# AdaLN transformer block: causal attention and top-two mixture-of-experts feed-forward

A Trainium2 kernel in raw Bass, and a series of changes to it. Each change is traced through the code, then its result is given.

`Queues` keeps one instruction list per engine, and `put` returns a token, a semaphore with its count, that later instructions name as a wait. Attention runs in windows `w` from -3 to 16, of which 0 to 15 take one group of four heads each, all cut into slots: TensorE writes scores into `PS`, ScalarE takes `Exp` into `PR`, TensorE accumulates values and row sums in `PO`, and ScalarE copies `PO` to `OS`. DMAs from SP move `OS` into `OP` and `LD`; a reciprocal of the row sums comes back through `LR` as `LP`, Pool scales `OP`, and `item_out` projects it and adds the result into `X`. `item_ln2` saves `X` to `X2` and normalizes it, after which tokens are routed and scattered to `XS`. Expert tiles are then multiplied with `W1` and `W2`, stored to `YS`, and gathered back with the routing weights and the residual.

## The inputs

The reference program's inputs, by name, type and shape:

~~~text
L0_attn_x: float32 [4, 1024, 256]
L0_attn_W_qkv: float32 [768, 256]
L0_attn_b_qkv: float32 [768]
L0_attn_W_o: float32 [256, 256]
L0_attn_b_o: float32 [256]
L0_ffn_gate_w: float32 [256, 8]
L0_ffn_w1: float32 [8, 256, 512]
L0_ffn_w2: float32 [8, 512, 256]
L0_c: float32 [4, 256]
L0_wmod: float32 [256, 1536]
~~~

## The kernel

This version passes the check below. Parts that the changes do not touch are left out, as marked.

~~~python
from contextlib import ExitStack
import concourse.bass as bass
from concourse import mybir
F32 = mybir.dt.float32
FR = mybir.dt.float32r
BF16 = mybir.dt.bfloat16
I32 = mybir.dt.int32
U32 = mybir.dt.uint32
ACT = mybir.ActivationFunctionType
ALU = mybir.AluOpType
AX = mybir.AxisListType
B, T, D, H = 4, 1024, 256, 16
NT = T // 128
E, FF = 8, 512
NG = 4 * B
NEG = -1.0e30
EPS = 1e-5
NW = 24
SEGS = ((0, 3), (3, 4))
NTILES = tuple(((b1 - b0) * T * 2 + E * 127) // 128 for b0, b1 in SEGS)
class Sem:
    def __init__(self, handle, step=1):
        self.h, self.n, self.step = handle, 0, step
class Queues:
    def __init__(self):
        self.q = {e: [] for e in ("sync", "gpsimd", "scalar", "vector", "tensor")}
    def put(self, eng, fn, waits=(), sig=None):
        if sig is not None:
            sig.n += sig.step
        self.q[eng].append((tuple(w for w in waits if w is not None), fn, sig))
        return None if sig is None else (sig, sig.n)
    def play(self, name, eng):
# ... lines 33 to 43 left out
def adaln_block(nc, x, wqkvT, b_qk, b_v, woT, b_o, gate_w, w1, w2, cT, wmod, iota, out):
    ctx = ExitStack()
    Q = Queues()
    def sem(name, step=1):
        return Sem(ctx.enter_context(nc.semaphore(name)), step)
    def sb(name, shape, dt=F32, c=None):
        return (c or ctx).enter_context(nc.sbuf_tensor(name, shape, dt))
    def ps(name, shape, c=None):
        return (c or ctx).enter_context(nc.psum_tensor(name, shape, F32))
    with ctx:
        ident = sb("ident", [128, 128])
        X = sb("X", [128, B * NT, D])
        GB = sb("GB", [128, B, D])
        MOD = sb("MOD", [128, 8, B])
        SBB = sb("SBB", [128, B, D])
        CBB = sb("CBB", [128, B, D])
        LG = sb("LG", [128, B * NT, E])
        V8 = sb("V8", [128, B * NT, 8])
        I8 = sb("I8", [128, B * NT, 8], U32)
        IF = sb("IF", [128, B * NT, 2])
        TW = sb("TW", [128, 2, B * NT])
        OH = sb("OH", [128, 2, B * NT, E], BF16)
        OM = sb("OM", [128, B * NT, E], BF16)
        CC = sb("CC", [128, 25, E])
        TI = sb("TI", [128, E], I32)
        TC = sb("TC", [128, E + 1])
        TF = sb("TF", [128, E])
        DS = sb("DS", [128, 2, B * NT], U32)
        TQ = sb("TQ", [1, 64])
        TE = sb("TE", [1, len(SEGS), 64], I32)
        IO = sb("IO", [128, 64])
        LOW = sb("LOW", [128, 128], BF16)
        ONE = sb("ONE", [128, 128], BF16)
        hT = sb("hT", [128, 2, T])
        XN = sb("XN", [128, 4, D])
        H2 = XN[:, 0:2, :].rearrange("p a (k n) -> p (a k) n", k=2)
        BNS = sb("BNS", [128, 2, 6])
        MV = sb("MV", [128, B * NT, 2])
        RS = sb("RS", [128, B * NT])
        RT = sb("RT", [128, B * NT])
        VE = sb("VE", [128, B * NT])
        GW = sb("GW", [128, 2, E])
        att = ExitStack()
        identb = sb("identb", [128, 128], BF16, att)
        MT = sb("MT", [128, 128], BF16, att)
        MK = sb("MK", [128, 512], BF16, att)
        W = sb("W", [128, 2, 768], F32, att)
        WO = sb("WO", [128, 2, D], F32, att)
        GA = sb("GA", [128, B, D], F32, att)
        BQ = sb("BQ", [128, 4], F32, att)
        BV = sb("BV", [128, D], F32, att)
        BO = sb("BO", [128, D], F32, att)
        CS = sb("CS", [128, 2, B], F32, att)
        CB = XN[:, 0, :].rearrange("p (k n) -> p k n", k=2)
        V = sb("V", [128, 2, NT, H, 17], F32, att)
        SF = sb("SF", [128, 2, 512], F32, att)
        SP = sb("SP", [128, 3, 2, T], BF16, att)
        QK = sb("QK", [128, 3, 4, 2, T], BF16, att)
        PR = sb("PR", [128, 5, 2, 512], F32, att)
        OS = sb("OS", [128, 2, T], F32, att)
        OP = sb("OP", [128, 2, T], F32, att)
        LP = sb("LP", [128, T], F32, att)
        JK = sb("JK", [128, 2, 512], BF16, att)
        MXA = sb("MXA", [128, 2, 4, 8], F32, att)
        MXF = sb("MXF", [128, 2, 4, 4], F32, att)
        CR = sb("CR", [128, 4, 8], F32, att)
        CP = sb("CP", [128, 3, 4, 8], BF16, att)
        CT = sb("CT", [96, 2, 128], BF16, att)
        LC = sb("LC", [128, 64], F32, att)
        TM = sb("TM", [128, 2, D], F32, att)
        GBO = TM[:, 0, :]
        WM = PR[:, 0:3, :, :].rearrange("p a b n -> p (a b n)").rearrange("p (k n) -> p k n", k=2)
# ... lines 116 to 119 left out
        XL = sb("XL", [128, 4, D], F32, ffn)
        XT = sb("XT", [128, 2, 2, 128], F32, ffn)
        HS = sb("HS", [128, 2, FF], F32, ffn)
        HT = sb("HT", [128, 2, 4, 128], F32, ffn)
        YO = sb("YO", [128, 4, D], F32, ffn)
        YG = sb("YG", [128, 3, 2, D], F32, ffn)
        XR = sb("XR", [128, 3, D], F32, ffn)
        AC = sb("AC", [128, 3, D], F32, ffn)
        ffn.close()
        PX = ps("PX", [128, 512])
        pat = ExitStack()
        PS = [ps(f"PS{i}", [128, 512], pat) for i in range(3)]
        PM = [ps(f"PM{i}", [128, 512], pat) for i in range(3)]
        PO = ps("PO", [128, 512], pat)
        pat.close()
        pff = ExitStack()
        PXT = ps("PXT", [128, 4, 128], pff)
        PH = [ps(f"PH{i}", [128, 512], pff) for i in range(2)]
        PHT = [ps(f"PHT{i}", [128, 4, 128], pff) for i in range(2)]
        PY = [ps(f"PY{i}", [128, 512], pff) for i in range(2)]
        pff.close()
        CD = nc.dram_tensor("CD", [NG, 96, 128], BF16).ap()
        SD = nc.dram_tensor("SD", [2 * B, 3, 2, 128, T], BF16).ap()
        LD = nc.dram_tensor("LD", [2 * B, 8, T], F32).ap()
        X2 = nc.dram_tensor("X2", [B, T, D], F32).ap()
        XS = [nc.dram_tensor(f"XS{i}", [128 * n, D], F32).ap() for i, n in enumerate(NTILES)]
        YS = [nc.dram_tensor(f"YS{i}", [128 * n, D], F32).ap() for i, n in enumerate(NTILES)]
        LR = nc.dram_tensor("LR", [2 * B, 8, T], F32).ap()
        s_ld = [sem(f"s_ld{i}", 16) for i in range(6)]
        s_x = [sem(f"s_x{i}", 16) for i in range(B)]
        s_rep = [sem(f"s_rep{i}", 16) for i in range(3)]
        s_c1 = sem("s_c1", 16)
        s_c2 = sem("s_c2", 16)
        s_od = [sem(f"s_od{i}", 16) for i in range(2)]
        s_sp = sem("s_sp", 16)
        s_l1 = sem("s_l1", 16)
        s_l2 = sem("s_l2", 16)
        s_out = [sem(f"s_out{i}", 16) for i in range(3)]
        s_w1 = sem("s_w1", 16)
        s_z = sem("s_z", 16)
        s_x2 = [sem(f"s_x2{i}", 16) for i in range(B)]
        s_sc = [sem(f"s_sc{i}", 16) for i in range(len(SEGS))]
        s_xl = [sem(f"s_xl{i}", 16) for i in range(4)]
        s_yst = [sem(f"s_yst{i}", 16) for i in range(4)]
        s_yg = [sem(f"s_yg{i}", 16) for i in range(3)]
        s_xr = [sem(f"s_xr{i}", 16) for i in range(3)]
        s_fx = sem("s_fx")
        s_fh = sem("s_fh")
        s_ft = sem("s_ft")
        s_fy = sem("s_fy")
        s_st = sem("s_st")
        s_m = sem("s_m")
        s_pv = sem("s_pv")
        s_px = sem("s_px")
        s_act = sem("s_act")
        s_dve = sem("s_dve")
        s_pool = sem("s_pool")
        def act(fn, waits=()):
            return Q.put("scalar", fn, waits, s_act)
        def dve(fn, waits=()):
            return Q.put("vector", fn, waits, s_dve)
        def pool(fn, waits=()):
            return Q.put("gpsimd", fn, (*waits, (s_pool, s_pool.n)), s_pool)
        def pe(fn, waits=(), sig=None):
            return Q.put("tensor", fn, waits, sig)
        def dma(out_, in_, waits, sig):
            return Q.put("sync", lambda e: e.dma_start(out_, in_), waits, sig)
        t_xl = [dma(X[:, 0:NT, :], x[0].rearrange("(t p) d -> p t d", p=128), (), s_x[0])]
# ... lines 188 to 233 left out
        def norm_tile_stats(n, waits):
            k = n % 2
            t = dve(lambda e: e.bn_stats(BNS[:, k, :], X[:, n, :]), (*waits, bns_t[k]))
            bns_t[k] = dve(lambda e: e.bn_aggr(MV[:, n, :], BNS[:, k, :]), (t,))
            return bns_t[k]
# ... lines 239 to 298 left out
            def tiles(half):
                def go():
                    for n in range(4 * half, 4 * half + 4):
                        st["xn"] = norm_tile(b, n, (st["stats"], st["xn_free"]))
                return go
            def tr(k, half):
                def go():
                    last_px[0] = turn(b, k, half, st["xn"], PX, last_px[0], 0, 2)
                    t_hT[b] = last_px[0]
                return go
            return [tiles(0), tr(0, 0), tr(1, 0), tiles(1), tr(0, 1), tr(1, 1)]
        def item_stats(b0, b1):
            def go():
                for n in range(b0 * NT, b1 * NT):
                    t = norm_tile_stats(n, (t_xl[n // NT],))
                    if b0 > 0 and n % 4 == 3:
                        yield 1
                st["stats"] = norm_rstd(b0 * NT, b1 * NT, t)
            return go
        def item_v(b, tp):
            def go():
                for j in range(2):
                    n = 2 * tp + j
                    for k in range(2):
                        t = pe(lambda e, n=n, j=j, k=k: e.matmul(
                            PX[:, j * 256:(j + 1) * 256], hT[:, k, n * 128:(n + 1) * 128], W[:, k, 512:768],
                            start=(k == 0), stop=(k == 1)), (t_hT[b], last_px[0], t_w),
                            s_px if (j, k) == (1, 1) else None)
                st["hT_v"] = t
                last_px[0] = dve(lambda e: e.tensor_tensor(
                    V[:, b % 2, 2 * tp:2 * tp + 2, :, 0:16],
                    PX[:, :].rearrange("p (t h d) -> p t h d", t=2, h=H),
                    BV[:, :].rearrange("p (h d) -> p h d", h=H).unsqueeze(1).broadcast_to([128, 2, H, 16]),
                    ALU.add), (t, v_free.get(b - 2)))
                t_v[b] = last_px[0]
            return go
        def item_qk(u, which, half):
            b, c = divmod(u, 2)
            def go():
                for k in range(2):
                    t = pe(lambda e, k=k: e.matmul(
                        PX[:, :], W[:, k, which * 256 + c * 128:which * 256 + (c + 1) * 128],
                        hT[:, k, half * 512:(half + 1) * 512], start=(k == 0), stop=(k == 1)),
                        (t_hT[b], last_px[0], t_w), s_px if k == 1 else None)
                st["hT_free"] = t
                sl = slice(half * 512, (half + 1) * 512)
                bias = BQ[:, 2 * which + c:2 * which + c + 1]
                f = sf_n[0] % 2
                sf_n[0] += 1
                free = t_spd.get(u - 1)
                q = SF[:, f, :]
                last_px[0] = t = act(lambda e: e.activation(q, PX[:, :], ACT.Identity, bias=bias), (t, sf_free[f]))
                for n in range(2):
                    yield 1
                    part = SP[:, n, which, sl]
                    rest = q if n == 0 else SP[:, 2, which, sl]
                    t = dve(lambda e, part=part: e.tensor_copy(part, q), (t, free))
                    t = pool(lambda e, part=part, rest=rest: e.tensor_tensor(rest, q, part, ALU.subtract), (t,))
                sf_free[f] = t
                if (which, half) == (1, 1):
                    t_spd[u] = Q.put("gpsimd", lambda e: e.dma_start(
                        SD[u].rearrange("a w p t -> p (a w) t"), SP[:, :, :, :].rearrange("p a w t -> p (a w) t")),
                        (t,), s_sp)
            return go
        def replicate(g):
            r, u, gi = g % 3, g // 2, g % 4
            free = t_stfree.get(g - 3)
            t0 = pool(lambda e: e.memset(QK[96:128, r, :, 0, :], 0.0), (free,))
            r0 = 64 * (gi % 2)
            for n in range(6):
                for which, part in ((0, (0, 0, 0, 1, 1, 2)[n]), (1, (0, 1, 2, 0, 1, 0)[n])):
                    t_rep[g] = dma(QK[16 * n:16 * n + 16, r, :, which, :],
                                   SD[u, part, which, r0:r0 + 64, :].rearrange("(h r) t -> r h t", r=16),
                                   (t_spd[u], free), s_rep[r])
            t_pads[g] = (t0, t_pad)
        pm_n, pm_free = [0], [None] * 3
        jk_n, jk_t = [0], [None] * 2
        def m_steps(g):
            r, mb = g % 3, g % 2
            steps = []
            for h in range(4):
                for qt in range(8):
                    if qt >= 4:
                        steps.append((h, qt, 0, 4, False))
                        steps.append((h, qt, 4, qt + 1, True))
                    else:
                        steps.append((h, qt, 0, qt + 1, True))
            def mk(h, qt, k0, k1, diag, last):
                n = 128 * (k1 - k0)
                def go():
                    m = pm_n[0] % 3
                    pm_n[0] += 1
                    t = pe(lambda e: e.matmul(PM[m][:, 0:n], QK[:, r, h, 0, qt * 128:(qt + 1) * 128],
                                              QK[:, r, h, 1, k0 * 128:k1 * 128], start=True, stop=True),
                           (t_rep[g], *t_pads[g], pm_free[m]), s_m)
                    if diag:
                        jk = jk_n[0] % 2
                        jk_n[0] += 1
                        jk_t[jk] = pm_free[m] = dve(lambda e: e.tensor_tensor_reduce(
                            JK[:, jk, 0:n], PM[m][:, 0:n], MK[:, 512 - n:512], 1.0, -3.0e38, ALU.add, ALU.max,
                            MXA[:, mb, h, qt:qt + 1]), (t, t_const, t_c.get(g - 2), jk_t[jk]))
                    else:
                        pm_free[m] = dve(lambda e: e.tensor_reduce(MXF[:, mb, h, qt - 4:qt - 3], PM[m][:, 0:n],
                                                                   AX.X, ALU.max), (t,))
                    if last:
                        st["m_last", g] = (t, pm_free[m])
                return go
            return [mk(*s, last=(n == len(steps) - 1)) for n, s in enumerate(steps)]
        def item_c(g):
            r, mb = g % 3, g % 2
            def go():
                t_mm, t_mx = st["m_last", g]
                t = dve(lambda e: e.tensor_tensor(MXA[:, mb, :, 4:8], MXA[:, mb, :, 4:8], MXF[:, mb, :, :],
                                                  ALU.max), (t_mx,))
                src = MXA[:, mb, :, :]
                for n in range(3):
                    t = dve(lambda e, n=n, src=src: e.tensor_copy(CP[:, n, :, :], src), (t, st.get("cp_free")))
                    if n < 2:
                        t = dve(lambda e, n=n, src=src: e.tensor_tensor(CR[:, :, :], src, CP[:, n, :, :],
                                                                        ALU.subtract), (t,))
                        src = CR[:, :, :]
                yield 2
                pxb = PX[:, :].bitcast(BF16)[0:96, 0:128]
                t = st["cp_free"] = pe(lambda e: e.transpose(
                    pxb, CP[:, :, :, :].rearrange("p s h q -> p (s h q)"), identb[:, :]),
                    (t, last_px[0], t_const), s_px)
                last_px[0] = dve(lambda e: e.tensor_copy(CT[:, mb, :], pxb), (t, t_c.get(g - 2)))
                t = dma(CD[g], CT[:, mb, :], (last_px[0],), s_c1)
                t_c[g] = dma(QK[96:99, r, :, 0, :], CD[g].rearrange("(s h q) n -> s h (q n)", s=3, h=4),
                             (t, t_mm), s_c2)
            return go
        n_st = [0]
        ps_free = [None] * 3
        pr_free = [None] * 5
        po_free = [t_po]
        def st_steps(g):
            b, gi, r = g // 4, g % 4, g % 3
            steps, pvs = [], {}
            for f in range(2):
                for j in range(4 * f + 4):
                    for pair in range(2):
                        steps.append((f, j, pair))
            exps = {}
            def score(f, j, pair):
                def go(i):
                    k, slot = n_st[0] % 3, n_st[0] // 2 % 5
                    n_st[0] += 1
                    c0 = 128 * max(0, j - 4 * f)
                    diag = j >= 4 * f
                    h = 2 * pair + i
                    t = pe(lambda e: e.matmul(
                        PS[k][:, c0:512], QK[:, r, h, 1, j * 128:(j + 1) * 128],
                        QK[:, r, h, 0, 512 * f + c0:512 * f + 512], start=True, stop=True),
                        (t_c[g], t_rep[g], ps_free[k]), None if diag else s_st)
                    if diag:
                        t = pe(lambda e: e.matmul(
                            PS[k][:, c0:c0 + 128], identb[:, :], MT[:, :], start=False, stop=True,
                            skip_group_check=True), (t_const,), s_st)
                    t_stfree[g] = t
                    ps_free[k] = act(lambda e: e.activation(PR[:, slot, i, c0:512], PS[k][:, c0:512], ACT.Exp,
                                                            scale=0.25), (t, pr_free[slot], st["wm_free"]))
                    exps[f, j, h] = (ps_free[k], slot, c0)
                return go
            def pv(f, j):
                def go():
                    last = j == 4 * f + 3
                    for i in range(4):
                        te, slot, c0 = exps[f, j, i]
                        t = pe(lambda e, i=i, slot=slot, c0=c0: e.matmul(
                            PO[32 * i:32 * i + 17, c0:512], V[:, b % 2, j, 4 * gi + i, :],
                            PR[:, slot, i % 2, c0:512], start=(j == 0), stop=last, skip_group_check=True),
                            (te, t_v[b], po_free[0] if j == 0 else None), s_pv if i == 3 else None)
                    for pr in range(2):
                        pr_free[exps[f, j, 2 * pr][1]] = t
                    v_free[b] = t
                    if last:
                        po_free[0] = act(lambda e: e.activation(OS[:, g % 2, 512 * f:512 * f + 512], PO[:, :],
                                                                ACT.Copy), (t, t_ost.get(g - 2), st["gates"]))
                        st["os", g] = po_free[0]
                return go
            for n, (f, j, pair) in enumerate(steps):
                if pair == 1:
                    pvs[n + 2] = pv(f, j)
            return [score(*s) for s in steps], pvs
        def item_od(g):
            b, gi = g // 4, g % 4
            c = gi // 2
            def go():
                w8 = (st["os", g], op_free[0], st.get(("op", 2 * b + c - 2)))
                for i in range(4):
                    row = 16 * ((4 * gi + i) % 8)
                    dma(OP[row:row + 16, c, :], OS[32 * i:32 * i + 16, g % 2, :], w8, s_od[g % 2])
                h0 = 4 * (gi % 2)
                t_ost[g] = dma(LD[g // 2, h0:h0 + 4, :], OS[16:128:32, g % 2, :], w8, s_od[g % 2])
            return go
        def item_recip(u):
            def go():
                t = dma(LC[:, :], LD[u].rearrange("h (a n) -> (h a) n", a=16), (t_ost[2 * u + 1],), s_l1)
                yield 11
                t = dve(lambda e: e.reciprocal(LC[:, :], LC[:, :]), (t,))
                t = dma(LR[u].rearrange("h (a n) -> (h a) n", a=16), LC[:, :], (t,), s_l1)
                for h in range(8):
                    st["lp"] = dma(LP[16 * h:16 * h + 16, :], LR[u, h, :].partition_broadcast(16),
                                   (t, st.get("lp_free")), s_l2)
            return go
        def item_div(u):
            c = u % 2
            def go():
                st["lp_free"] = st["op"] = st["op", u] = pool(
                    lambda e: e.tensor_tensor(OP[:, c, :], OP[:, c, :], LP[:, :], ALU.mult), (st["lp"],))
            return go
        st["tm"] = t_zero
        def item_out(b, tp):
            def go():
                for j in range(2):
                    n = 2 * tp + j
                    for c in range(2):
                        t = pe(lambda e, n=n, j=j, c=c: e.matmul(
                            PX[:, j * 256:(j + 1) * 256], OP[:, c, n * 128:(n + 1) * 128], WO[:, c, :],
                            start=(c == 0), stop=(c == 1)), (st["op"], last_px[0], t_w),
                            s_px if (j, c) == (1, 1) else None)
                op_free[0] = t
                last_px[0] = t = dve(lambda e: e.tensor_tensor(
                    TM[:, :, :], PX[:, :].rearrange("p (t d) -> p t d", t=2),
                    GA[:, b:b + 1, :].broadcast_to([128, 2, D]), ALU.mult), (t, st["tm"], st["xb", min(b + 1, B - 1)]))
                xs = X[:, b * NT + 2 * tp:b * NT + 2 * tp + 2, :]
                st["tm"] = pool(lambda e: e.tensor_tensor(xs, xs, TM[:, :, :], ALU.add), (t, st["xb", b]))
            return go
        def item_bias(b):
            def go():
                t = pool(lambda e: e.tensor_tensor(GBO, GA[:, b, :], BO[:, :], ALU.mult),
                         (st["gates"], t_w, st["tm"], st.get(("xb", b - 1))))
                xs = X[:, b * NT:(b + 1) * NT, :]
                st["xb", b] = pool(lambda e: e.tensor_tensor(
                    xs, xs, GBO.unsqueeze(1).broadcast_to([128, NT, D]), ALU.add), (t, st["xn"]))
            return go
        t_lg, t_h2, t_route, t_sc = {}, {}, {}, {}
        def item_ln2(b):
            n0 = b * NT
            def go():
                t_x2 = (st["tm"], st["xb", b])
                for n in range(n0, n0 + NT):
                    t = norm_tile_stats(n, t_x2)
                    if n % 4 == 3:
                        yield 1
                ts = norm_rstd(n0, n0 + NT, t)
                t_d = dma(X2[b].rearrange("(t p) d -> p t d", p=128), X[:, n0:n0 + NT, :], t_x2, s_x2[b])
                yield 3
                for tp in range(4):
                    for n in range(n0 + 2 * tp, n0 + 2 * tp + 2):
                        t = dve(lambda e, n=n: e.tensor_scalar(X[:, n, :], X[:, n, :], MV[:, n, 0:1], RS[:, n:n + 1],
                                                               ALU.subtract, ALU.mult), (ts, t_d))
                    xs = X[:, n0 + 2 * tp:n0 + 2 * tp + 2, :]
                    t = pool(lambda e, xs=xs: e.tensor_tensor(
                        xs, xs, CBB[:, b:b + 1, :].broadcast_to([128, 2, D]), ALU.mult), (t, st["cbb"]))
                    t_h2[b, tp] = pool(lambda e, xs=xs: e.tensor_tensor(
                        xs, xs, SBB[:, b:b + 1, :].broadcast_to([128, 2, D]), ALU.add), (t,))
                    yield 1
            return go
        def item_logits(b, tp):
            n0 = b * NT + 2 * tp
            def go():
                for i in range(4):
                    t = pe(lambda e, i=i: e.transpose(PX[:, i * 128:(i + 1) * 128],
                                                      X[:, n0 + i // 2, (i % 2) * 128:(i % 2 + 1) * 128], ident[:, :]),
                           (t_h2[b, tp], last_px[0]), s_px if i == 3 else None)
                t_t = last_px[0] = act(lambda e: e.activation(H2[:, :, :].rearrange("p a n -> p (a n)"), PX[:, :],
                                                              ACT.Copy), (t, st["xn_free"]))
                yield 1
                for i in range(4):
                    t = pe(lambda e, i=i: e.matmul(PX[:, (i // 2) * E:(i // 2 + 1) * E], H2[:, i, :], GW[:, i % 2, :],
                                                   start=(i % 2 == 0), stop=(i % 2 == 1)),
                           (t_t, last_px[0], t_gw), s_px if i == 3 else None)
                st["xn_free"] = t
                t_lg[b] = last_px[0] = dve(lambda e: e.tensor_copy(
                    LG[:, n0:n0 + 2, :].rearrange("p a n -> p (a n)"), PX[:, 0:2 * E]), (t,))
            return go
        def item_route(s):
            b0, b1 = SEGS[s]
            n0, nt = b0 * NT, (b1 - b0) * NT
            sl = slice(n0, n0 + nt)
            def go():
                t = t_lg[b1 - 1]
                for n in range(n0, n0 + nt):
                    t1 = dve(lambda e, n=n: e.max(V8[:, n, :], LG[:, n, :]), (t,))
                for n in range(n0, n0 + nt):
                    t2 = dve(lambda e, n=n: e.max_index(I8[:, n, :], V8[:, n, :], LG[:, n, :]), (t1,))
                ti = dve(lambda e: e.tensor_copy(IF[:, sl, :], I8[:, sl, 0:2]), (t2,))
                for k in range(2):
                    t = dve(lambda e, k=k: e.tensor_tensor(
                        OH[:, k, sl, :], IO[:, 0:E].unsqueeze(1).broadcast_to([128, nt, E]),
                        IF[:, sl, k:k + 1].broadcast_to([128, nt, E]), ALU.is_equal), (ti, t_io))
                t_m = dve(lambda e: e.tensor_tensor(OM[:, sl, :], OH[:, 0, sl, :], OH[:, 1, sl, :], ALU.add), (t,))
                td = dve(lambda e: e.tensor_tensor(TW[:, 0, sl], V8[:, sl, 1], V8[:, sl, 0], ALU.subtract), (t1,))
                td = act(lambda e: e.activation(TW[:, 1, sl], TW[:, 0, sl], ACT.Exp), (td,))
                yield 1
                t_oh = t_m
                om = OM[:, sl, :].rearrange("p a n -> p (a n)")
                pe(lambda e: e.matmul(PX[:, 0:nt * E], LOW[:, :], om, start=True, stop=True),
                   (t_m, t_low, last_px[0]))
                t = pe(lambda e: e.matmul(PX[:, 256:256 + nt * E], ONE[:, :], om, start=True, stop=True), (), s_px)
                rk, cn = LG[:, sl, :], V8[:, sl, :]
                dve(lambda e: e.tensor_copy(rk.rearrange("p a n -> p (a n)"), PX[:, 0:nt * E]), (t, t2))
                last_px[0] = t_r = dve(lambda e: e.tensor_copy(cn.rearrange("p a n -> p (a n)"),
                                                               PX[:, 256:256 + nt * E]), (t, td))
                t = dve(lambda e: e.memset(CC[:, 0, :], 0.0))
                for i in range(nt):
                    t = dve(lambda e, i=i: e.tensor_tensor(CC[:, i + 1, :], CC[:, i, :], V8[:, n0 + i, :], ALU.add),
                            (t, t_r))
                t = dve(lambda e: e.tensor_scalar(TF[:, :], CC[:, nt, :], 127.0, None, ALU.add), (t,))
                t = dve(lambda e: e.tensor_copy(TI[:, :], TF[:, :]), (t,))
                t = dve(lambda e: e.tensor_scalar(TI[:, :], TI[:, :], 7, None, ALU.logical_shift_right), (t,))
                t = dve(lambda e: e.tensor_copy(TF[:, :], TI[:, :]), (t,))
                t = dve(lambda e: e.memset(TC[:, 0:1], 0.0), (t,))
                for i in range(E):
                    t = dve(lambda e, i=i: e.tensor_tensor(TC[:, i + 1:i + 2], TC[:, i:i + 1], TF[:, i:i + 1],
                                                           ALU.add), (t,))
                q = NTILES[s]
                tt = dve(lambda e: e.tensor_scalar(TQ[:, 0:q], IO[0:1, 0:q], TC[0:1, 1:2], None, ALU.is_ge), (t,))
                for i in range(2, E + 1):
                    tt = dve(lambda e, i=i: e.scalar_tensor_tensor(
                        out=TQ[:, 0:q], in0=IO[0:1, 0:q], scalar=TC[0:1, i:i + 1], in1=TQ[:, 0:q],
                        op0=ALU.is_ge, op1=ALU.add), (tt,))
                tt = dve(lambda e: e.tensor_scalar(TQ[:, 0:q], TQ[:, 0:q], float(E - 1), None, ALU.min), (tt,))
                st["te", s] = dve(lambda e: e.tensor_copy(TE[:, s, 0:q], TQ[:, 0:q]), (tt,))
                t = dve(lambda e: e.tensor_tensor(rk, rk, CC[:, 0:nt, :], ALU.add), (t,))
                t_b = dve(lambda e: e.tensor_scalar(TF[:, :], TC[:, 0:E], 128.0, None, ALU.mult), (t,))
                t = dve(lambda e: e.tensor_tensor(rk, rk, TF[:, :].unsqueeze(1).broadcast_to([128, nt, E]),
                                                  ALU.add), (t_b,))
                for k in range(2):
                    t = dve(lambda e, k=k: e.tensor_tensor(cn, rk, OH[:, k, sl, :], ALU.mult), (t, t_oh))
                    t = dve(lambda e, k=k: e.tensor_reduce(IF[:, sl, k], cn, AX.X, ALU.add), (t,))
                    t_route[s] = t = dve(lambda e, k=k: e.tensor_copy(DS[:, k, sl], IF[:, sl, k]), (t,))
                t = dve(lambda e: e.tensor_scalar(TW[:, 0, sl], TW[:, 1, sl], 1.0, None, ALU.add), (td,))
                t = dve(lambda e: e.reciprocal(TW[:, 0, sl], TW[:, 0, sl]), (t,))
                st["tw", s] = dve(lambda e: e.tensor_tensor(TW[:, 1, sl], TW[:, 1, sl], TW[:, 0, sl], ALU.mult), (t,))
            return go
        def item_scatter(s, n):
            def go():
                b = n // NT
                for k in range(2):
                    t_sc[s] = Q.put("gpsimd", lambda e, k=k: e.indirect_dma_start(
                        XS[s], bass.IndirectOffsetOnAxis(ap=DS[:, k, n:n + 1], axis=0), X[:, n, :], None,
                        bounds_check=128 * NTILES[s] - 1, oob_is_err=True),
                        (t_route[s], t_zero, t_h2[b, n % NT // 2]), s_sc[s])
            return go
# ... lines 645 to 647 left out
        def run(f):
            r = f() if callable(f) else f
            if r is not None:
                n = next(r, None)
                if n is not None:
                    pending.setdefault(now[0] + n, []).append(r)
        for w in range(-3, NG + 1):
            at = {k: [] for k in range(NW + 3)}
            fill = {k: ([], []) for k in range(NW + 3)}
            def place(k, f):
                at[k].append(f)
            g2 = w + 2
            if 0 <= g2 < NG:
                replicate(g2)
            if w >= 1:
                if w % 4 == 1 and w > 4:
                    place(14, item_od(w - 1))
                else:
                    item_od(w - 1)()
                if w % 2 == 0:
                    place(0, item_recip(w // 2 - 1))
                    place(18, item_div(w // 2 - 1))
            if w >= 5 and w % 4 == 1 or w == NG:
                b = (w - 1) // 4 - 1 + (w == NG)
                for tp, k in enumerate((7, 8, 10, 12) if w < NG else (19, 20, 21, 22)):
                    place(k, item_out(b, tp))
            if w >= 5 and w % 4 == 1 and w // 4 - 1 < B - 1:
                place(16, item_ln2(w // 4 - 1))
            if w >= 5 and w % 4 == 2 and w // 4 - 1 < B - 1:
                for tp in range(4):
                    place(9 + 2 * tp, item_logits(w // 4 - 1, tp))
            if w == 14:
                place(20, item_route(0))
            if w == 15:
                for n in range(3 * NT):
                    place(n, item_scatter(0, n))
            if w == -3:
                place(0, item_stats(0, 1))
            if w == -2:
                place(0, item_gates)
                place(10, item_stats(1, B))
            if (w + 3) % 4 == 0 and (w + 3) // 4 < B:
                for k, f in zip((0, 1, 2, 4, 5, 6), items_norm((w + 3) // 4)):
                    place(k, f)
            if (w + 2) % 4 == 0 and (w + 2) // 4 < B:
                place(12, item_bias((w + 2) // 4))
                for tp in range(4):
                    place(2 + 2 * tp, item_v((w + 2) // 4, tp))
            if (w + 3) % 2 == 0 and (w + 3) // 2 < 2 * B:
                for n in range(4):
                    place(13 + 2 * n, item_qk((w + 3) // 2, n // 2, n % 2))
            if 0 <= w + 1 < NG:
                for n, f in enumerate(maxes[w + 1][12:]):
                    fill[n // 2][n % 2].append(f)
                place(17, item_c(w + 1))
            if 0 <= w + 2 < NG:
                maxes[w + 2] = m_steps(w + 2)
                for n, f in enumerate(maxes[w + 2][0:12]):
                    fill[18 + n // 2][n % 2].append(f)
            if 0 <= w < NG:
                scores, pvs = st_steps(w)
            else:
                scores, pvs = [], {}
            for k in range(NW + 2):
# ... lines 712 to 719 left out
                for f in pending.pop(now[0], []) + at[k]:
                    run(f)
                if k in pvs:
                    pvs[k]()
                if k < NW - 1 or w == NG:
                    now[0] += 1
        t_attn = st["tm"]
        t_allpe = [(s_st, s_st.n), (s_m, s_m.n), (s_pv, s_pv.n), (s_px, s_px.n)]
        t_alleng = [(s_act, s_act.n), (s_dve, s_dve.n), (s_pool, s_pool.n)]
        t_alldma = [(s, s.n) for s in s_rep] + [(s_c1, s_c1.n), (s_c2, s_c2.n), (s_od[0], s_od[0].n), (s_od[1], s_od[1].n), (s_sp, s_sp.n), (s_l1, s_l1.n),
                                                      (s_l2, s_l2.n)]
        bar = t_allpe + t_alleng + t_alldma
        for eng in ("sync", "gpsimd", "scalar", "vector", "tensor"):
            Q.put(eng, None, bar)
        for h in range(2):
            es = slice(4 * h, 4 * h + 4)
            dma(W1[:, es, :, :], w1[es].rearrange("e (k p) f -> p e k f", p=128), (), s_w1)
            t_w1 = dma(W2[:, es, :, :], w2[es].rearrange("e (k p) d -> p e k d", p=128), (), s_w1)
        tiles = [(s, i) for s in range(len(SEGS)) for i in range(NTILES[s])]
        NF = len(tiles)
# ... lines 740 to 744 left out
        def f_load(t):
            s, i = tiles[t]
            t_xload[t] = dma(XL[:, t % 4, :], XS[s][128 * i:128 * i + 128, :], (t_sc[s], xl_free[t % 4]), s_xl[t % 4])
        def f_turn_x(t):
            k = t % 2
            for c in range(2):
                w = pe(lambda e, c=c: e.transpose(PXT[:, c, :], XL[:, t % 4, c * 128:(c + 1) * 128], ident[:, :]),
                       (t_xload[t], pxt_free[0]), s_fx if c == 1 else None)
            xl_free[t % 4] = w
            t_xt[t] = pxt_free[0] = act(lambda e: e.activation(XT[:, k, :, :], PXT[:, 0:2, :], ACT.Copy),
                                        (w, xt_free[k]))
        def expert(e, t):
            s, i = tiles[t]
            return e.value_load(TE[0:1, s, i:i + 1], min_val=0, max_val=E - 1)
        def f_up(t):
            k = t % 2
            waits = (t_xt[t], t_w1, ph_free[k], st["te", tiles[t][0]])
            def go(e):
                v = expert(e, t)
                for c in range(2):
                    ins = e.matmul(PH[k][:, :], XT[:, k, c, :],
                                   W1[:, bass.ds(v, 1), c, :].rearrange("p a n -> p (a n)"),
                                   start=(c == 0), stop=(c == 1))
                return ins
# ... lines 769 to 777 left out
        def f_down(t):
            k, (s, i) = t % 2, tiles[t]
            def go(e):
                v = expert(e, t)
                for c in range(4):
                    ins = e.matmul(PY[k][:, 0:256], HT[:, k, c, :],
                                   W2[:, bass.ds(v, 1), c, :].rearrange("p a n -> p (a n)"),
                                   start=(c == 0), stop=(c == 3))
                return ins
            ht_free[k] = w = pe(go, (t_ht[t], py_free[k]), s_fy)
            y = t % 4
            py_free[k] = w = dve(lambda e: e.tensor_copy(YO[:, y, :], PY[k][:, 0:256]), (w, yo_free[y]))
            yo_free[y] = dma(YS[s][128 * i:128 * i + 128, :], YO[:, y, :], (w,), s_yst[y])
            t_yall[s, y] = yo_free[y]
        ac_free, yg_free, xr_free = [None] * 3, [None] * 3, [None] * 3
        c_n = [0]
        def item_gather(s, n):
            def go():
                b, r = n // NT, c_n[0] % 3
                c_n[0] += 1
                rows = slice(128 * (n % NT), 128 * (n % NT) + 128)
                for k in range(2):
                    t_g = Q.put("gpsimd", lambda e, k=k: e.indirect_dma_start(
                        YG[:, r, k, :], None, YS[s], bass.IndirectOffsetOnAxis(ap=DS[:, k, n:n + 1], axis=0),
                        bounds_check=128 * NTILES[s] - 1, oob_is_err=True),
                        (*[t_yall[s, y] for y in range(4)], yg_free[r]), s_yg[r])
                t_x = dma(XR[:, r, :], X2[b, rows, :], ((s_x2[b], 16), xr_free[r]), s_xr[r])
                yield 2
                t = dve(lambda e: e.tensor_scalar(AC[:, r, :], YG[:, r, 0, :], TW[:, 0, n:n + 1], None, ALU.mult),
                        (t_g, st["tw", s], ac_free[r]))
                yg_free[r] = t = dve(lambda e: e.scalar_tensor_tensor(
                    out=AC[:, r, :], in0=YG[:, r, 1, :], scalar=TW[:, 1, n:n + 1], in1=AC[:, r, :],
                    op0=ALU.mult, op1=ALU.add), (t,))
                t = dve(lambda e: e.tensor_tensor(AC[:, r, :], AC[:, r, :], GB[:, b, :], ALU.mult), (t,))
                xr_free[r] = t = dve(lambda e: e.tensor_tensor(AC[:, r, :], AC[:, r, :], XR[:, r, :], ALU.add),
                                     (t, t_x))
                ac_free[r] = dma(out[b, rows, :], AC[:, r, :], (t,), s_out[r])
            return go
        at = {}
        def place_f(k, f):
            at.setdefault(k, []).append(f)
        place_f(0, item_ln2(B - 1))
        for tp in range(4):
            place_f(8 + 2 * tp, item_logits(B - 1, tp))
        place_f(18, item_route(1))
        for n in range(NT):
            place_f(24 + n, item_scatter(1, 3 * NT + n))
        n_a = NTILES[0] + 3
        for n in range(3 * NT):
            place_f(n_a + n, item_gather(0, n))
        for n in range(NT):
            place_f(NF + 3 + n, item_gather(1, 3 * NT + n))
        pending.clear()
        now[0] = 0
# ... lines 832 to 834 left out
        for t in range(NF + 4 + NT):
            if t + 3 < NF:
                loads.append(t + 3)
            while loads and tiles[loads[0]][0] in t_sc:
                f_load(loads.pop(0))
            if t < NF:
# ... lines 841 to 856 left out
        def _(eng):
            Q.play("sync", eng)
        @block.gpsimd
        def _(eng):
            Q.play("gpsimd", eng)
        @block.scalar
        def _(eng):
            Q.play("scalar", eng)
        @block.vector
        def _(eng):
            Q.play("vector", eng)
        @block.tensor
        def _(eng):
            Q.play("tensor", eng)
def kernel(**inputs):
# ... lines 872 to 891 left out
    for name, a in src.items():
        a = np.ascontiguousarray(a)
        arrays[f"in_{name}"] = a
        args.append(nc.dram_tensor(f"in_{name}", a.shape, mb.dt.from_np(a.dtype), kind="ExternalInput").ap())
    args.append(nc.dram_tensor("out_0", (4, 1024, 256), mb.dt.float32, kind="ExternalOutput").ap())
# ... lines 897 to 900 left out
~~~

## The check

Each version is built for the chip and then run in the instruction-level simulator with its race detector on. The run must end, and the outputs must be finite and agree with the reference within bounds. A version can fail by a data race (a PSUM bank conflict among them), a semaphore race, a deadlock, NaN or inf, wrong values, a read of memory that it has not written, or a refusal by the build. The simulator fills memory that was never written with NaN and refuses most reads of bytes that still belong to an earlier tile.

## Change 1, to the kernel above

~~~diff
--- before.py
+++ after.py
@@ -150,7 +150,7 @@
         s_rep = [sem(f"s_rep{i}", 16) for i in range(3)]
         s_c1 = sem("s_c1", 16)
         s_c2 = sem("s_c2", 16)
-        s_od = [sem(f"s_od{i}", 16) for i in range(2)]
+        s_od = sem("s_od", 16)
         s_sp = sem("s_sp", 16)
         s_l1 = sem("s_l1", 16)
         s_l2 = sem("s_l2", 16)
@@ -487,9 +487,9 @@
                 w8 = (st["os", g], op_free[0], st.get(("op", 2 * b + c - 2)))
                 for i in range(4):
                     row = 16 * ((4 * gi + i) % 8)
-                    dma(OP[row:row + 16, c, :], OS[32 * i:32 * i + 16, g % 2, :], w8, s_od[g % 2])
+                    dma(OP[row:row + 16, c, :], OS[32 * i:32 * i + 16, g % 2, :], w8, s_od)
                 h0 = 4 * (gi % 2)
-                t_ost[g] = dma(LD[g // 2, h0:h0 + 4, :], OS[16:128:32, g % 2, :], w8, s_od[g % 2])
+                t_ost[g] = dma(LD[g // 2, h0:h0 + 4, :], OS[16:128:32, g % 2, :], w8, s_od)
             return go
         def item_recip(u):
             def go():
@@ -535,8 +535,8 @@
         t_lg, t_h2, t_route, t_sc = {}, {}, {}, {}
         def item_ln2(b):
             n0 = b * NT
-            def go():
-                t_x2 = (st["tm"], st["xb", b])
+            t_x2 = (st["tm"], st["xb", b])
+            def go():
                 for n in range(n0, n0 + NT):
                     t = norm_tile_stats(n, t_x2)
                     if n % 4 == 3:
@@ -726,7 +726,7 @@
         t_attn = st["tm"]
         t_allpe = [(s_st, s_st.n), (s_m, s_m.n), (s_pv, s_pv.n), (s_px, s_px.n)]
         t_alleng = [(s_act, s_act.n), (s_dve, s_dve.n), (s_pool, s_pool.n)]
-        t_alldma = [(s, s.n) for s in s_rep] + [(s_c1, s_c1.n), (s_c2, s_c2.n), (s_od[0], s_od[0].n), (s_od[1], s_od[1].n), (s_sp, s_sp.n), (s_l1, s_l1.n),
+        t_alldma = [(s, s.n) for s in s_rep] + [(s_c1, s_c1.n), (s_c2, s_c2.n), (s_od, s_od.n), (s_sp, s_sp.n), (s_l1, s_l1.n),
                                                       (s_l2, s_l2.n)]
         bar = t_allpe + t_alleng + t_alldma
         for eng in ("sync", "gpsimd", "scalar", "vector", "tensor"):
@@ -816,7 +816,7 @@
         at = {}
         def place_f(k, f):
             at.setdefault(k, []).append(f)
-        place_f(0, item_ln2(B - 1))
+        place_f(0, lambda: item_ln2(B - 1)())
         for tp in range(4):
             place_f(8 + 2 * tp, item_logits(B - 1, tp))
         place_f(18, item_route(1))
~~~

The change merges the two `s_od` semaphores into one, and reads `t_x2` when `item_ln2(b)` is called instead of when its body runs, with the final call wrapped in a lambda. Two things are to be checked: whether a wait on `t_ost[g]` proves that every `item_od(g)` transfer has landed, and whether `t_x2` covers the last `item_out` write to batch `b` of `X`.

`item_od(g)` issues five transfers of 16, so on the merged `s_od` `t_ost[0]` is 80 and `t_ost[1]` is 160. `item_od(0)` is queued at the start of window 1 and `item_od(1)` at the start of window 2. The second one's `w8` holds `st["os", 1]`, `op_free[0]` and an absent `("op", -2)`; none of these is an `s_od` count.

In window 2 `pvs[9]` queues the Activation copy into `OS[:, 0, 0:512]`, which waits on `t_ost[0]`. The Trainium skill's DMA page says that a later DMA's early engine completions can fill an earlier one's count on a shared semaphore. SP does wait for 160 in `item_recip(0)`, but `yield 11` puts the reciprocal behind that wait at slot 11, after the copy. Either group can supply the 80: a semaphore race.

`place(16, item_ln2(w // 4 - 1))` now captures `st["tm"]` while window 5 is being filled. It is still `t_zero`, since `item_out(0, tp)` runs at slots 7 to 12, so the `X2` store misses those Pool writes to `X`. This second fault lies three windows later.

Verdict: it fails with a semaphore race.

Result: the version failed with a semaphore race.

~~~text
SemaphoreRace: Activation (I-2240) waits for semaphore $115 s_od >= 80, which can be met by SP (I-134) (incremented it to 80) and also by SP (I-159) (incremented it to 160): on hardware the wait may pass after either.
~~~

## Change 2, to the kernel above

~~~diff
--- before.py
+++ after.py
@@ -535,8 +535,8 @@
         t_lg, t_h2, t_route, t_sc = {}, {}, {}, {}
         def item_ln2(b):
             n0 = b * NT
-            def go():
-                t_x2 = (st["tm"], st["xb", b])
+            t_x2 = (st["tm"], st["xb", b])
+            def go():
                 for n in range(n0, n0 + NT):
                     t = norm_tile_stats(n, t_x2)
                     if n % 4 == 3:
@@ -660,19 +660,16 @@
             if 0 <= g2 < NG:
                 replicate(g2)
             if w >= 1:
-                if w % 4 == 1 and w > 4:
-                    place(14, item_od(w - 1))
-                else:
-                    item_od(w - 1)()
+                item_od(w - 1)()
                 if w % 2 == 0:
                     place(0, item_recip(w // 2 - 1))
-                    place(18, item_div(w // 2 - 1))
-            if w >= 5 and w % 4 == 1 or w == NG:
-                b = (w - 1) // 4 - 1 + (w == NG)
-                for tp, k in enumerate((7, 8, 10, 12) if w < NG else (19, 20, 21, 22)):
-                    place(k, item_out(b, tp))
+                    place(14, item_div(w // 2 - 1))
+            if w >= 4 and w % 4 == 0:
+                b = w // 4 - 1
+                for tp in range(4):
+                    place(17 + 2 * tp, item_out(b, tp))
             if w >= 5 and w % 4 == 1 and w // 4 - 1 < B - 1:
-                place(16, item_ln2(w // 4 - 1))
+                place(6, lambda b=w // 4 - 1: item_ln2(b)())
             if w >= 5 and w % 4 == 2 and w // 4 - 1 < B - 1:
                 for tp in range(4):
                     place(9 + 2 * tp, item_logits(w // 4 - 1, tp))
~~~

The change reads `t_x2` when `item_ln2(b)` is called, always runs `item_od` at window start, and moves `item_div`, `item_out` and `item_ln2` to other slots. Two things are to be checked: whether `item_od` overwrites `OP` only after the last `item_out` matmul has read it, and whether `t_x2` covers the last `item_out` write to batch `b` of `X`.

Window `4b + 4` ends batch `b`. `item_recip` resumes at slot 11 and sets `st["lp"]`, `item_div(2b + 1)` follows at slot 14, and `item_out(b, tp)` runs at slots 17, 19, 21 and 23, inside the 26 slots of `range(NW + 2)`. Each `item_out` stores the `s_px` token of its fourth matmul in `op_free[0]`. For `b` below 3 the next write to `OP` is `item_od(4b + 4)`, called at the start of window `4b + 5`, so its `w8` holds the token of `item_out(b, 3)`. Matmuls complete in program order, so that count covers all sixteen reads of `OP`.

The lambda calls `item_ln2(b)` at slot 6 of window `4b + 5`, after slot 23 of window `4b + 4` has set `st["tm"]` to the Pool add of `tp` 3. For `b` 3 the adds run in window 16, and `place_f(0, item_ln2(B - 1))` is reached after the window loop. `pool` gives every operation the wait `(s_pool, s_pool.n)`, so the last token also covers the three earlier adds. Both `bn_stats` and the `X2` store carry `t_x2`, so their reads of `X` are ordered.

Verdict: it passes the check.

Result: the version passed the check.

## Change 3, to the kernel above

~~~diff
--- before.py
+++ after.py
@@ -494,7 +494,7 @@
         def item_recip(u):
             def go():
                 t = dma(LC[:, :], LD[u].rearrange("h (a n) -> (h a) n", a=16), (t_ost[2 * u + 1],), s_l1)
-                yield 11
+                yield 7
                 t = dve(lambda e: e.reciprocal(LC[:, :], LC[:, :]), (t,))
                 t = dma(LR[u].rearrange("h (a n) -> (h a) n", a=16), LC[:, :], (t,), s_l1)
                 for h in range(8):
~~~

The change shortens the yield in `item_recip` from 11 to 7, so the reciprocal of `LC`, the store to `LR` and the broadcast into `LP` are queued four slots earlier. Two things are to be checked: whether the broadcast overwrites `LP` only after the previous `item_div` has read it, and whether the reciprocal runs only after the `LD` load into `LC` has landed.

`item_div(u - 1)` runs at slot 18 of window `2u` and stores its Pool token in `st["lp_free"]`. `item_recip(u)` starts at slot 0 of window `2u + 2` and resumes at slot 7, so it picks up that token. All eight broadcasts wait on `(t, st.get("lp_free"))`, so none overwrites `LP` before the multiply has read it. `item_div(u)` at slot 18 still follows the new `st["lp"]`.

`s_l1` rises by 32 per `u`: the `LC` load reaches `32u + 16` and the `LR` store `32u + 32`. The broadcasts of `u - 1` make SP wait for `32u` before the load is issued, so no other transfer can fill the count that the reciprocal waits for.

The load waits for `t_ost[2u + 1]` on `s_od[1]`, while `item_od(2u)` counts on `s_od[0]`. Both `LD` stores have four rows and use the same four engines; the `OP` copies have 16 rows and use all 16. The Trainium skill's DMA page states that an engine's increment lands after all its earlier writes, so both groups have landed.

Verdict: it passes the check.

Result: the version passed the check.

## Change 4, to the kernel above

~~~diff
--- before.py
+++ after.py
@@ -441,7 +441,8 @@
             exps = {}
             def score(f, j, pair):
                 def go(i):
-                    k, slot = n_st[0] % 3, n_st[0] // 2 % 5
+                    k = n_st[0] // 2 % 2
+                    slot = n_st[0] // 2 % 5
                     n_st[0] += 1
                     c0 = 128 * max(0, j - 4 * f)
                     diag = j >= 4 * f
~~~

The change selects the `PS` tile by score pair, modulo two, so both scores of a pair use the same `PS[k]`, while `slot` is computed as before. Two things are to be checked: whether the second score's matmul into `PS[k]` waits for the first score's `Exp` to read it, and whether every `ps_free[k]` wait names a signal that the queues can reach.

`n_st[0]` grows by one per score, so `n_st[0] // 2 % 2` gives two consecutive scores one tile and alternates between `PS[0]` and `PS[1]`. The first score's `Exp` token is stored in `ps_free[k]`, and the second score's matmul carries `(t_c[g], t_rep[g], ps_free[k])`, so it overwrites the bank only after that `Exp` has read it. On a diagonal block the mask matmul with `start=False` follows its own score and raises `s_st`, so the `Exp` sees the masked sum. The next pair on the tile waits for the second score's `Exp`. The two results go to separate halves, `PR[:, slot, 0]` and `PR[:, slot, 1]`.

`put` raises `sig.n`, appends the instruction and returns `(sig, sig.n)`, so a token names an instruction that is already queued. The second score waits on the first `Exp`, which waits on the first score's `s_st`, on `pr_free[slot]` and on `st["wm_free"]`. Each score raises `s_st` exactly once, on the mask matmul if `diag` and otherwise on itself. All these waits point backward in build order, so no circle can close, and a tile's first wait is `None`, which `put` drops.

Verdict: it passes the check.

Result: the version passed the check.
